# A change to a kernel

A Trainium2 kernel in raw Bass. Each change is traced through the code before it is run; then its result is given, and at the end why.

## The inputs

From the reference program:

~~~python
kernel_name = 'mk_adaln_d1_jaxref_r8_d071d9'
_drawn_inputs = setup_inputs
def setup_inputs(seed: int=0):
    np.random.seed(seed)
    _w = jnp.asarray
    def _L0_attn_setup():
        import jax, jax.numpy as jnp
        import numpy as np
        BLOCK_H = 32
        BLOCK_W = 32
        N_FEAT = 512
        K_FEAT = 512
        key = jax.random.key(seed)
        k1, k2, k3 = jax.random.split(key, 3)
        data = jax.random.normal(k1, (4, 128, K_FEAT), dtype=jnp.float32)
        weight = jax.random.normal(k2, (N_FEAT, K_FEAT), dtype=jnp.float32) * 0.02
        nb, kb = (N_FEAT // BLOCK_H, K_FEAT // BLOCK_W)
        block_pattern = jax.random.randint(k3, (nb, kb), 0, 2, dtype=jnp.int32)
        mask = jnp.repeat(jnp.repeat(block_pattern, BLOCK_H, axis=0), BLOCK_W, axis=1)
        return {'data': data, 'weight': weight, 'mask': mask}
    _L0_attn_in = _L0_attn_setup()
    def _L0_ffn_setup():
        import jax, jax.numpy as jnp
        import numpy as np
        HIDDEN = 512
        INTER = 1376
        SPARSITY = 0.5
        def _ternary_weight(key, out_dim, in_dim, sparsity):
            k_mask, k_sign = jax.random.split(key)
            nonzero = jax.random.bernoulli(k_mask, 1.0 - sparsity, (out_dim, in_dim))
            sign = jnp.where(jax.random.bernoulli(k_sign, 0.5, (out_dim, in_dim)), 1.0, -1.0)
            return (nonzero * sign).astype(jnp.float32)
        key = jax.random.key(seed)
        kx, kg, ku, kd, ksg, ksu, ksd = jax.random.split(key, 7)
        x = jax.random.normal(kx, (4, 256, HIDDEN), dtype=jnp.float32)
        Wg = _ternary_weight(kg, INTER, HIDDEN, SPARSITY)
        Wu = _ternary_weight(ku, INTER, HIDDEN, SPARSITY)
        Wd = _ternary_weight(kd, HIDDEN, INTER, SPARSITY)
        ag = jax.random.uniform(ksg, (INTER,), dtype=jnp.float32, minval=0.5, maxval=1.5) / np.sqrt(HIDDEN)
        au = jax.random.uniform(ksu, (INTER,), dtype=jnp.float32, minval=0.5, maxval=1.5) / np.sqrt(HIDDEN)
        ad = jax.random.uniform(ksd, (HIDDEN,), dtype=jnp.float32, minval=0.5, maxval=1.5) / np.sqrt(INTER)
        return {'x': x, 'Wg': Wg, 'Wu': Wu, 'Wd': Wd, 'ag': ag, 'au': au, 'ad': ad}
    _L0_ffn_in = _L0_ffn_setup()
    _L0_c = _w((lambda *s: np.random.randn(*s).astype(np.float32) * 0.05)(2, 512))
    _L0_wmod = _w((lambda *s: np.random.randn(*s).astype(np.float32) * 0.05)(512, 6 * 512) * 512 ** (-0.5))
    _d = {'L0_attn_data': _L0_attn_in['data'], 'L0_attn_weight': _L0_attn_in['weight'], 'L0_attn_mask': _L0_attn_in['mask'], 'L0_ffn_Wg': _L0_ffn_in['Wg'], 'L0_ffn_Wu': _L0_ffn_in['Wu'], 'L0_ffn_Wd': _L0_ffn_in['Wd'], 'L0_ffn_ag': _L0_ffn_in['ag'], 'L0_ffn_au': _L0_ffn_in['au'], 'L0_ffn_ad': _L0_ffn_in['ad'], 'L0_c': _L0_c, 'L0_wmod': _L0_wmod}
    _x0 = _d['L0_attn_data']
    _d['L0_attn_data'] = jax.random.normal(jax.random.fold_in(jax.random.key(seed), 1), (2, 512, 512), dtype=_x0.dtype)
    del _x0
    return _d
def setup_inputs(seed=0):
    import zlib
    import numpy as np
    out = dict(_drawn_inputs(seed))
    spreads = {}
    factors = {'L0_ffn_ag': 3.044, 'L0_ffn_au': 3.55, 'L0_ffn_ad': 3.581}
    for name, (base, spread) in spreads.items():
        noise = np.random.default_rng([zlib.crc32(name.encode()), seed]).standard_normal(out[name].shape)
        drawn = base * np.exp(spread * noise) if base else spread * noise
        out[name] = jnp.asarray(drawn.astype(out[name].dtype))
    for name, factor in factors.items():
        out[name] = (out[name] * factor).astype(out[name].dtype)
    return out
~~~

## The kernel

This version passes the check below. Parts that the changes do not touch are left out, as marked.

~~~python
from contextlib import ExitStack
import concourse.bass as bass
from concourse import mybir
F32 = mybir.dt.float32
F32R = mybir.dt.float32r
I32 = mybir.dt.int32
U16 = mybir.dt.uint16
U8 = mybir.dt.uint8
ALU = mybir.AluOpType
ACT = mybir.ActivationFunctionType
AX_X = mybir.AxisListType.X
P = 128
D = 512
KT = D // P
NB = 2
TT = 4
SEQ = TT * P
F = 1376
C = -(-F // P)
FT = F - (C - 1) * P
BLK = 32
NBLK = D // BLK
EPS = 1e-5
GATE_MIN = 0.25
STEPS = NB * C
WARM_UP = 18
BY_POOL = 6
H1_CHUNK = C + -NB * KT * SEQ // (3 * D)
LAG = 2
SHIFT = BLK + NB
CHECKS_AT = {0: 3, 2: 1, 3: 2}
GROUPS = [(0, 5), (5, C)]
GROUP_OF = [g for g, (a, b) in enumerate(GROUPS) for _ in range(a, b)]
def gu_bank(s, u):
    return 3 if (s, u) == (1, 1) else (2 * s + u + 2) % 3
def adaln_block(nc, x, att_w, att_mask, cond, mod_ln1, mod_ln2, mod_gate, w_gu, w_gu_tail, w_down,
                scales, scales_tail, down_scale, out):
    with ExitStack() as ctx:
        def sb(name, shape, dt=F32):
            return ctx.enter_context(nc.sbuf_tensor(name, shape, dt))
        def sem(name):
            return ctx.enter_context(nc.semaphore(name))
        xt = sb("xt", [P, NB * TT, D])
        xn = sb("xn", [P, TT, D])
        ht = sb("ht", [P, NB, KT, 2, SEQ], F32R)
        hbuf = sb("hbuf", [P, 2, SEQ])
# ... lines 47 to 54 left out
        junk = sb("junk", [P, 3 * D], U8)
        scal = sb("scal", [P, C, 2])
        adc = sb("adc", [P, KT])
        gcol = sb("gcol", [P, 2, KT, NB])
# ... lines 59 to 61 left out
        ident = sb("ident", [P, P])
# ... lines 63 to 68 left out
        modc = sb("modc", [P, 2, KT, 4])
        bns = sb("bns", [P, 2 * NB, TT, 6])
        mv = sb("mv", [P, 2 * NB, TT, 2])
        veps = sb("veps", [P, 2 * NB, TT])
        rstd = sb("rstd", [P, 2 * NB, TT])
        mhalf = sb("mhalf", [P, TT])
# ... lines 75 to 78 left out
        h1 = wffn[:, H1_CHUNK:C, :].rearrange("p c n -> p (c n)")[:, 0:NB * KT * SEQ]\
# ... lines 80 to 82 left out
        def raw_gu(c, u, k):
            return wffn[:, c, (u * KT + k) * P:(u * KT + k + 1) * P]
        def raw_d(c):
            return wffn[:, c, 2 * D:3 * D]
        def whi_d(s):
            return whi_dn[:, s % 3, :]
        bank = [ctx.enter_context(nc.psum_tensor(f"bank{i}", [P, D], F32)) for i in range(8)]
        d_cond = sem("d_cond")
        d_x = [sem(f"d_x{t}") for t in range(NB * TT)]
# ... lines 92 to 96 left out
        d_ffn = [sem(f"d_ffn{c}") for c in range(C)]
        d_small = sem("d_small")
        d_out = sem("d_out")
        zeroed = sem("zeroed")
        tail_zero = sem("tail_zero")
        ident_z = sem("ident_z")
# ... lines 103 to 108 left out
        cols_ok = sem("cols_ok")
        modc_ok = sem("modc_ok")
        gate_s = sem("gate_s")
        gate_a = sem("gate_a")
        gate_m = sem("gate_m")
        gcol_ok = sem("gcol_ok")
        gate_done = sem("gate_done")
        gate_ok = sem("gate_ok")
        msum_ok = sem("msum_ok")
        blk_done = sem("blk_done")
        keep_ok = sem("keep_ok")
        masked = sem("masked")
        bn_done = sem("bn_done")
        stats_ok = sem("stats_ok")
        veps_ok = sem("veps_ok")
        rstd_ok = sem("rstd_ok")
        xn_ok = sem("xn_ok")
        xt_done = sem("xt_done")
        h_ok = sem("h_ok")
        h_hi = sem("h_hi")
        h_lo = sem("h_lo")
        att_done = sem("att_done")
        att_read = sem("att_read")
        x1_ok = sem("x1_ok")
        checked = sem("checked")
        flagv_ok = sem("flagv_ok")
        flag_done = sem("flag_done")
        flag_ok = sem("flag_ok")
        wgu_hi = sem("wgu_hi")
        wd_hi = sem("wd_hi")
        gate_mm = sem("gate_mm")
# ... lines 140 to 142 left out
        in_hi = sem("in_hi")
        in_lo = sem("in_lo")
        down_mm = sem("down_mm")
        acc_mm = sem("acc_mm")
        acc_read = sem("acc_read")
        out_ok = sem("out_ok")
        out_last = sem("out_last")
        def wait_down(eng, s):
            if s % C == C - 1:
                eng.wait_ge(acc_mm, TT * (s // C + 1))
            else:
                eng.wait_ge(down_mm, s - s // C + 1)
        block = ctx.enter_context(nc.Block())
        @block.sync
        def _(sp):
            for t in range(TT):
                sp.dma_start(xt[:, t, :], x[t * P:(t + 1) * P, :]).then_inc(d_x[t], 16)
            def load_att(k):
                sp.dma_start(maskt[:, k, :], att_mask[k * P:(k + 1) * P, :]).then_inc(d_mask[k], 16)
                sp.dma_start(modw[:, k // 2, 2 * (k % 2):2 * (k % 2) + 2, :], mod_ln1[k])\
                  .then_inc(d_ln1[k], 16)
                sp.dma_start(awork[:, k, :], att_w[k * P:(k + 1) * P, :]).then_inc(d_att[k], 16)
            def load_x(t):
                sp.dma_start(xt[:, t, :], x[t * P:(t + 1) * P, :]).then_inc(d_x[t], 16)
            for k in range(KT):
                load_att(k)
            for t in range(TT, NB * TT):
                load_x(t)
            sp.dma_start(modw[:, 2, :, :], mod_gate[0]).then_inc(d_gate[0], 16)
            sp.wait_ge(rows_done, 2)
            sp.dma_start(modw[:, 0, :, :], mod_ln2[0]).then_inc(d_ln2[0], 16)
            for c in range(C):
                if c == H1_CHUNK:
                    sp.wait_ge(att_done, NB * TT)
                if c == 1:
                    sp.wait_ge(rows_done, 4)
                    sp.dma_start(modw[:, 1, :, :], mod_ln2[1]).then_inc(d_ln2[1], 16)
                if c < C - 1:
                    sp.dma_start(wffn[:, c, 0:2 * D], w_gu[c]).then_inc(d_ffn[c], 16)
                    sp.dma_start(raw_d(c), w_down[c * P:(c + 1) * P, :]).then_inc(d_ffn[c], 16)
                else:
                    sp.wait_ge(tail_zero, 1)
                    sp.dma_start(wffn[:, c, 0:2 * D].rearrange("p (n i) -> p n i", i=P)[:, :, 0:FT],
                                 w_gu_tail).then_inc(d_ffn[c], 16)
                    sp.dma_start(wffn[0:FT, c, 2 * D:3 * D], w_down[c * P:F, :])\
                      .then_inc(d_ffn[c], 16)
                if c == 4:
                    sp.wait_ge(rows_done, KT + 1)
                    sp.dma_start(modw[:, 2, :, :], mod_gate[1]).then_inc(d_gate[1], 16)
            for n in range(BY_POOL):
                sp.wait_ge(out_ok, n + 1)
                sp.dma_start(out[n * P:(n + 1) * P, :], xt[:, n, :]).then_inc(d_out, 16)
            sp.wait_ge(d_out, 16 * NB * TT)
        @block.gpsimd
        def _(pool):
            pool.memset(ident[:, :], 0.0).then_inc(ident_z, 1)
            pool.memset(mhalf[:, :], -0.5).then_inc(ident_z, 1)
            pool.wait_ge(ident_z, 2)
            pool.affine_select(out=ident[:, :], in_=ident[:, :], compare_op=ALU.not_equal, fill=1.0,
                               base=0, pattern=[[-1, P]], channel_multiplier=1).then_inc(ident_ok, 1)
            def inverse_deviation(q, half):
                two = slice(2 * half, 2 * half + 2)
                pool.wait_ge(stats_ok, TT * q + 2 * half + 2)
                pool.tensor_scalar(veps[:, q, two], mv[:, q, two, 1], EPS, None, ALU.add)\
                    .then_inc(veps_ok, 1)
                pool.wait_ge(veps_ok, 2 * q + half + 1)
                pool.tensor_tensor(rstd[:, q, two], veps[:, q, two], mhalf[:, 0:2], ALU.pow)\
                    .then_inc(rstd_ok, 1)
            def mask_weights(k):
                pool.wait_ge(d_att[k], 16)
                pool.wait_ge(keep_ok, k + 1)
                w = awork[:, k, :].rearrange("p (b i) -> p b i", i=BLK)
                pool.tensor_tensor(w, w, keep[:, k, :].unsqueeze(2).to_broadcast([P, NBLK, BLK]),
                                   ALU.mult).then_inc(masked, 1)
            def add_to_x(b, t):
                n = b * TT + t
                pool.wait_ge(att_read, n + 1)
                pool.tensor_tensor(xt[:, n, :], xt[:, n, :], xn[:, t, :], ALU.add).then_inc(x1_ok, 1)
            inverse_deviation(0, 0)
            inverse_deviation(0, 1)
            for k in range(KT):
                mask_weights(k)
            inverse_deviation(1, 0)
            inverse_deviation(1, 1)
            for b in range(NB):
                for t in range(TT):
                    add_to_x(b, t)
                inverse_deviation(2 + b, 0)
                inverse_deviation(2 + b, 1)
                if b == 0:
                    pool.wait_ge(att_done, NB * TT)
                    pool.memset(wffn[:, C - 1, :], 0.0).then_inc(tail_zero, 1)
            for n in range(BY_POOL):
                pool.wait_ge(acc_read, n + 1)
                pool.tensor_tensor(xt[:, n, :], xt[:, n, :], xn[:, n % TT, :], ALU.add)\
                    .then_inc(out_ok, 1)
        @block.scalar
        def _(act):
            act.dma_start(condt[:, :, :], cond).then_inc(d_cond, 16)
            act.dma_start(scal[:, 0:C - 1, :], scales).then_inc(d_small, 16)
            act.dma_start(adc[:, :], down_scale).then_inc(d_small, 16)
            act.wait_ge(zeroed, 2)
            act.dma_start(scal[0:FT, C - 1, :], scales_tail).then_inc(d_small, 16)
            act.wait_ge(d_cond, 16)
            act.wait_ge(zeroed, 3)
            act.activation(sc[:, :, :].rearrange("p j (i m) -> p j i m", m=SHIFT)[:, :, :, 0:NB],
                           condt[:, :, :].unsqueeze(2).to_broadcast([P, KT, KT, NB]), ACT.Silu)\
               .then_inc(silu_c, 1)
            ROWS_BANK = [6, 6, 6, 6, 6, 2, 2, 3]
            ROWS_SLOT = [0, 1, 0, 1, 2, 0, 1, 2]
            ROWS_LAST = {2: 0, 3: 1, 5: 2, 6: 3, 7: 4}
            def copy_rows(n):
                act.wait_ge(rows_done, n + 1)
                if n in ROWS_LAST:
                    act.wait_ge(cols_done, ROWS_LAST[n] + 1)
                act.activation(rows[:, ROWS_SLOT[n], :], bank[ROWS_BANK[n]][:, 0:P], ACT.Copy)\
                   .then_inc(rows_copied, 1)
            def copy_gate(n, src):
                act.wait_ge(gate_done, n + 1)
                act.wait_ge(msum_ok, KT)
                act.activation(gates[:, n, :], src[:, :], ACT.Copy).then_inc(gate_ok, 1)
            def modulate(n):
                q, k = divmod(n, KT)
                layer, b = divmod(q, NB)
                act.wait_ge(xt_done, n + 1)
                act.wait_ge(modc_ok, k + 1 if layer == 0 else KT + 1 + k // 2)
                if q < 2:
                    dst = h1[:, b, k, :]
                else:
                    dst = hbuf[:, n % 2, :]
                    if n >= 10:
                        act.wait_ge(h_lo, n - 9)
                src = bank[4 + n % 2] if q < 2 else bank[n % 2] if q == 2 else bank[3]
                act.activation(dst, src[:, :], ACT.Identity,
                               bias=modc[:, layer, k, 2 + b:3 + b],
                               scale=modc[:, layer, k, b:b + 1]).then_inc(h_ok, 1)
            def check_chunk(c):
                act.wait_ge(d_ffn[c], 32)
                if c == C - 1:
                    act.wait_ge(tail_zero, 1)
                if c:
                    act.wait_ge(checked, c)
                low = wffn[:, c, :].bitcast(U16).rearrange("p (n h) -> p n h", h=2)[:, :, 0]
                act.activation(junk[:, :], low, ACT.Copy, accum_out=chk[:, c:c + 1])\
                   .then_inc(checked, 1)
            def round_gu(s):
                act.wait_ge(d_ffn[s % C], 32)
                if s >= 2:
                    act.wait_ge(up_mm, s - 1)
                act.activation(whi_gu[:, s % 2, :], wffn[:, s % C, 0:2 * D], ACT.Copy)\
                   .then_inc(wgu_hi, 1)
            def round_d(s):
                if s >= 3:
                    wait_down(act, s - 3)
                act.activation(whi_d(s), raw_d(s % C), ACT.Copy).then_inc(wd_hi, 1)
            for k in range(KT):
                copy_rows(k)
                modulate(k)
            check_at = iter(range(C))
            copy_rows(4)
            modulate(4)
            modulate(5)
            copy_gate(0, bank[6])
            modulate(6)
            modulate(7)
            copy_gate(1, bank[7])
            check_chunk(next(check_at))
            copy_rows(5)
            check_chunk(next(check_at))
            copy_rows(6)
            for _ in range(3):
                check_chunk(next(check_at))
            round_gu(0)
            for n in range(8, 12):
                modulate(n)
            for s in range(STEPS):
                if s + 1 < STEPS:
# ... lines 320 to 324 left out
                if s == 0:
                    act.wait_ge(d_small, 48)
                if s >= 2:
                    act.wait_ge(inner_ok, s - 1)
                act.activation(silu_g[:, s % 2, :], bank[gu_bank(s, 0)][:, :], ACT.Silu,
                               scale=scal[:, s % C, 0:1]).then_inc(silu_ok, 1)
                round_d(s)
                if s > 0:
# ... lines 333 to 342 left out
            for n in range(BY_POOL, NB * TT):
                act.wait_ge(out_last, n - BY_POOL + 1)
                act.dma_start(out[n * P:(n + 1) * P, :], xt[:, n, :]).then_inc(d_out, 16)
        @block.vector
        def _(dve):
            dve.memset(blkones[:, :], 0.0).then_inc(zeroed, 1)
            dve.memset(scal[:, C - 1, :], 0.0).then_inc(zeroed, 1)
            dve.memset(sc[:, :, :], 0.0).then_inc(zeroed, 1)
            dve.memset(oneplus[:, :], 0.0).then_inc(zeroed, 1)
            dve.wait_ge(zeroed, 4)
            for g in range(P // BLK):
                s = slice(g * BLK, (g + 1) * BLK)
                dve.memset(blkones[s, s], 1.0).then_inc(consts_ok, 1)
            dve.memset(onecol[:, :], 1.0).then_inc(consts_ok, 1)
            ones = oneplus[:, :].rearrange("p (g v b) -> p g v b", g=2, v=2)[:, :, 0, :]
            dve.memset(ones, 1.0).then_inc(consts_ok, 1)
            def stats(q, t):
                n = q * TT + t
                if q < 2:
                    dve.wait_ge(d_x[n], 16)
                else:
                    dve.wait_ge(x1_ok, n - NB * TT + 1)
                dve.bn_stats(bns[:, q, t, :], xt[:, n % (NB * TT), :]).then_inc(bn_done, 1)
                dve.wait_ge(bn_done, n + 1)
                dve.bn_aggr(mv[:, q, t, :], bns[:, q, t, :]).then_inc(stats_ok, 1)
            def normalise(q, tiles=range(TT)):
                if q:
                    dve.wait_ge(xt_done, TT * q)
                if q >= 2:
                    dve.wait_ge(x1_ok, TT * (q - 1))
                for t in tiles:
                    if t % 2 == 0:
                        dve.wait_ge(rstd_ok, 2 * q + t // 2 + 1)
                        dve.wait_ge(stats_ok, TT * q + t + 2)
                    dve.tensor_scalar(xn[:, t, :], xt[:, q % NB * TT + t, :], mv[:, q, t, 0:1],
                                      rstd[:, q, t:t + 1], ALU.subtract, ALU.mult).then_inc(xn_ok, 1)
            def sum_mask(k):
                dve.wait_ge(d_mask[k], 16)
                dve.tensor_reduce(msum[:, k, :], maskt[:, k, :].rearrange("p (b i) -> p b i", i=BLK),
                                  AX_X, ALU.add).then_inc(msum_ok, 1)
            def keep_blocks(k):
                dve.wait_ge(blk_done, k + 1)
                dve.tensor_scalar(keep[:, k, :], bank[7][:, 0:NBLK], 0.0, None, ALU.is_gt)\
                   .then_inc(keep_ok, 1)
            def sum_columns(use, count, src):
                dve.wait_ge(cols_done, use + 1)
                part = src[:, 0:P].rearrange("p (j r) -> p r j", r=BLK)[:, 0:count * NB, :]
                dve.tensor_reduce(colv[:, use, 0:count, :].rearrange("p i b -> p (i b)"), part, AX_X, ALU.add)\
                   .then_inc(cols_ok, 1)
                dve.wait_ge(cols_ok, use + 1)
            def mod_columns(n):
                use = n if n < KT else n + 1
                count = 2 if n < KT else KT
                sum_columns(use, count, bank[7 if n < KT else 7 - n])
                dve.wait_ge(consts_ok, 6)
                dst = modc[:, 0, n, :] if n < KT else \
                    modc[:, 1, 2 * (n - KT):2 * (n - KT) + 2, :].rearrange("p k v -> p (k v)")
                dve.tensor_tensor(dst, colv[:, use, 0:count, :].rearrange("p i b -> p (i b)"),
                                  oneplus[:, 0:count * NB], ALU.add).then_inc(modc_ok, 1)
            def split(n):
                b, k = divmod(n - NB * KT, KT)
                i = n - NB * KT + 1
                dve.wait_ge(h_ok, n + 1)
                dve.tensor_copy(ht[:, b, k, 0, :], hbuf[:, n % 2, :]).then_inc(h_hi, 1)
                dve.wait_ge(h_hi, i)
                dve.tensor_tensor(ht[:, b, k, 1, :], hbuf[:, n % 2, :],
                                  ht[:, b, k, 0, :].bitcast(F32), ALU.subtract).then_inc(h_lo, 1)
            def guard_gate(layer, src):
                use = KT if layer == 0 else 2 * KT - 1
                sum_columns(use, KT, src)
                g = colv[:, use, :, :]
                half_sign, gate = gscr[:, layer, :, :], gcol[:, layer, :, :]
                dve.tensor_scalar(half_sign, g, 0.0, 0.5, ALU.is_ge, ALU.subtract)\
                   .then_inc(gate_s, 1)
                dve.wait_ge(gate_s, layer + 1)
                dve.scalar_tensor_tensor(gate, half_sign, 2.0, g, ALU.mult, ALU.mult)\
                   .then_inc(gate_a, 1)
                dve.wait_ge(gate_a, layer + 1)
                dve.scalar_tensor_tensor(gate, gate, GATE_MIN, half_sign, ALU.max, ALU.mult)\
                   .then_inc(gate_m, 1)
                if layer == 1:
                    dve.wait_ge(gate_m, 2)
                    dve.wait_ge(d_small, 48)
                    dve.tensor_tensor(gate, gate, adc[:, :].unsqueeze(2).to_broadcast([P, KT, NB]),
                                      ALU.mult).then_inc(gcol_ok, 1)
            def gate_linear(b, t):
                n = b * TT + t
                dve.wait_ge(att_done, n + 1)
                dve.wait_ge(gate_ok, b + 1)
                dve.wait_ge(xt_done, TT * NB + TT * b)
                if b:
                    dve.wait_ge(x1_ok, TT)
                dve.scalar_tensor_tensor(xn[:, t, :], bank[4 * b + t][:, :], 2.0, gates[:, b, :],
                                         ALU.mult, ALU.mult).then_inc(att_read, 1)
            def flag_vector(g):
                a, z = GROUPS[g]
                dve.wait_ge(checked, z)
                dve.tensor_reduce(flagv[:, g:g + 1], chk[:, a:z], AX_X, ALU.max)\
                   .then_inc(flagv_ok, 1)
            def read_flag(g):
                dve.wait_ge(flag_done, g + 1)
                dve.tensor_scalar(flags[0:1, g:g + 1], bank[3][0:1, 0:1], 0.0, None, ALU.is_gt)\
                   .then_inc(flag_ok, 1)
            def ffn_inner(s):
                c = s % C
                if s == 0:
                    dve.wait_ge(d_small, 48)
                dve.wait_ge(up_mm, s + 1)
                dve.wait_ge(silu_ok, s + 1)
                if s >= 2:
                    dve.wait_ge(in_lo, s - 1)
                dve.scalar_tensor_tensor(inner[:, s % 2, :], bank[gu_bank(s, 1)][:, :],
                                         scal[:, c, 1:2], silu_g[:, s % 2, :],
                                         ALU.mult, ALU.mult).then_inc(inner_ok, 1)
                dve.wait_ge(inner_ok, s + 1)
# ... lines 458 to 461 left out
                dve.wait_ge(in_hi, s + 1)
                dve.tensor_tensor(lo, inner[:, s % 2, :], hi.bitcast(F32), ALU.subtract)\
                   .then_inc(in_lo, 1)
            def gate_ffn(b, t):
                n = b * TT + t
                dve.wait_ge(acc_mm, n + 1)
                dve.wait_ge(gate_ok, NB + b + 1)
                dve.wait_ge(xt_done, 4 * TT)
                if b:
                    dve.wait_ge(out_ok, TT)
                dve.scalar_tensor_tensor(xn[:, t, :], bank[4 + t][:, :], 2.0, gates[:, 2 + b, :],
                                         ALU.mult, ALU.mult).then_inc(acc_read, 1)
            for t in range(TT):
                stats(0, t)
            normalise(0, (0, 1))
            sum_mask(0)
            normalise(0, (2, 3))
            keep_blocks(0)
            mod_columns(0)
            sum_mask(1)
            keep_blocks(1)
            mod_columns(1)
            sum_mask(2)
            keep_blocks(2)
            sum_mask(3)
            mod_columns(2)
            keep_blocks(3)
            stats(1, 0)
            stats(1, 1)
            mod_columns(3)
            stats(1, 2)
            stats(1, 3)
            normalise(1)
            guard_gate(0, bank[7])
            for t in range(TT):
                gate_linear(0, t)
            for t in range(TT):
                stats(2, t)
            mod_columns(4)
            normalise(2)
            mod_columns(5)
            flag_vector(0)
            read_flag(0)
            for n in range(8, 12):
                split(n)
            for s in range(STEPS):
# ... lines 508 to 514 left out
                if s == 0:
                    stats(3, 0)
                    stats(3, 1)
                if s == 1:
                    stats(3, 2)
                    stats(3, 3)
                if s == 2:
                    normalise(3)
                if s == 3:
                    guard_gate(1, bank[3])
# ... lines 525 to 537 left out
        def _(pe):
            def mod_rows(n, count, src, dst):
                if n == 0:
                    pe.wait_ge(silu_c, 1)
                for i in range(count):
                    for j in range(KT):
                        last = pe.matmul(dst[BLK * j:BLK * (j + 1), 0:P], sc[:, j, i * BLK:(i + 1) * BLK],
                                         src(j)[:, i * P:(i + 1) * P], start=(i == 0), stop=(i == count - 1))
                last.then_inc(rows_done, 1)
            def rows_ln1(k):
                pe.wait_ge(d_ln1[k], 16)
                if k:
                    pe.wait_ge(rows_copied, k)
                m = modw[:, k // 2, 2 * (k % 2):2 * (k % 2) + 2, :].rearrange("p a n -> p (a n)")
                mod_rows(k, 2, lambda j: m[:, j * (D // 2):(j + 1) * (D // 2)], bank[6])
            def columns(slot, dst):
                pe.transpose(dst[:, 0:P], rows[:, slot, :], ident[:, :]).then_inc(cols_done, 1)
            def columns_ln1(k):
                pe.wait_ge(rows_copied, k + 1)
                pe.wait_ge(keep_ok, k + 1)
                columns(k % 2, bank[7])
            def mask_blocks(k):
                pe.wait_ge(msum_ok, k + 1)
                pe.wait_ge(consts_ok, 6)
                if k:
                    pe.wait_ge(modc_ok, k)
                pe.matmul(bank[7][:, 0:NBLK], blkones[:, :], msum[:, k, :], start=True, stop=True)\
                  .then_inc(blk_done, 1)
            def transposes(n):
                q, k = divmod(n, KT)
                dst = bank[4 + n % 2] if q < 2 else bank[n % 2] if q == 2 else bank[3]
                if k == 0:
                    pe.wait_ge(xn_ok, TT * (q + 1))
                if q == 2 and k < 2:
                    pe.wait_ge(att_read, k + 1)
                elif q == 3:
                    pe.wait_ge(h_ok, n)
                elif n >= 2:
                    pe.wait_ge(h_ok, n - 1)
                for t in range(TT):
                    last = pe.transpose(dst[:, t * P:(t + 1) * P], xn[:, t, k * P:(k + 1) * P],
                                        ident[:, :])
                last.then_inc(xt_done, 1)
            def linear(b, k, t):
                if t == 0:
                    pe.wait_ge(h_ok, TT * b + k + 1)
                    if b == 0:
                        pe.wait_ge(masked, k + 1)
                if b == 1 and k == 0:
                    if t < 2:
                        pe.wait_ge(h_ok, 7 + t)
                    else:
                        pe.wait_ge(gate_ok, t - 1)
                last = pe.matmul(bank[4 * b + t][:, :], h1[:, b, k, t * P:(t + 1) * P],
                                 awork[:, k, :], start=(k == 0), stop=(k == KT - 1))
                if k == KT - 1:
                    last.then_inc(att_done, 1)
            def gate_all(layer, b, dst):
                for k in range(KT):
                    last = pe.transpose(dst[:, k * P:(k + 1) * P],
                                        gcol[:, layer, k, b:b + 1].to_broadcast([P, P]),
                                        ident[:, :])
                last.then_inc(gate_done, 1)
            def flag_sum(g):
                pe.wait_ge(flagv_ok, g + 1)
                pe.matmul(bank[3][0:1, 0:1], flagv[:, g:g + 1], onecol[:, :], start=True, stop=True)\
                  .then_inc(flag_done, 1)
            general = []
            def load_flag(g):
                pe.wait_ge(flag_ok, g + 1)
                general.append(pe.value_load(flags[0:1, g:g + 1], min_val=0, max_val=1))
            def gate_up_product(s, u, k, part, native):
                b, c = divmod(s, C)
                w = whi_gu[:, s % 2, (u * KT + k) * P:(u * KT + k + 1) * P]
                h = ht[:, b, k, part, :]
                if native:
                    w, h = raw_gu(c, u, k), h.bitcast(F32)
                return pe.matmul(bank[gu_bank(s, u)][:, :], w, h, start=(k == 0 and part == 0),
                                 stop=(k == KT - 1 and part == 1))
            def gate_up_first():
                pe.wait_ge(wgu_hi, 1)
                pe.wait_ge(modc_ok, KT + 2)
                pe.wait_ge(h_ok, 11)
                def products(native):
                    for k in range(KT):
                        for part in range(2):
                            pe.wait_ge(h_lo if part else h_hi, k + 1)
                            for u in range(2):
                                last = gate_up_product(0, u, k, part, native)
                                if k == KT - 1 and part == 1:
                                    last.then_inc(up_mm if u else gate_mm, 1)
                with pe.If(general[0]):
                    products(True)
                with pe.Else():
                    products(False)
            def gate_up(s):
                b, c = divmod(s, C)
                pe.wait_ge(wgu_hi, s + 1)
                def products(native):
                    for u, done in ((0, gate_mm), (1, up_mm)):
                        if u == 1 and s > 1:
                            pe.wait_ge(silu_ok, s)
                        for k in range(KT):
                            if c == 0 and u == 0:
                                pe.wait_ge(h_lo, TT * b + k + 1)
                            for part in range(2):
                                last = gate_up_product(s, u, k, part, native)
                        last.then_inc(done, 1)
                if s == 1:
                    pe.wait_ge(h_ok, 12)
                else:
                    pe.wait_ge(inner_ok, s - 1)
# ... lines 650 to 653 left out
            def down_product(s, t, native):
# ... lines 655 to 662 left out
                if c == C - 1:
                    last.then_inc(acc_mm, 1)
                elif t == TT - 1:
                    last.then_inc(down_mm, 1)
            def down(s):
                b, c = divmod(s, C)
# ... lines 669 to 681 left out
            def down_last():
# ... lines 683 to 685 left out
                def products(native):
                    for i, (s, t) in enumerate([(o, 0), (a, 0), (o, 1), (a, 1), (o, 2), (z, 0),
                                                (z, 1), (a, 2), (z, 2), (o, 3), (a, 3), (z, 3)]):
                        if i == 5:
                            pe.wait_ge(in_lo, z + 1)
                            pe.wait_ge(wd_hi, z + 1)
                        down_product(s, t, native)
                with pe.If(general[-1]):
                    products(True)
                with pe.Else():
                    products(False)
            def gate_rows():
                pe.wait_ge(d_gate[0], 16)
                pe.wait_ge(rows_copied, KT)
                mod_rows(4, KT, lambda j: modw[:, 2, j, :], bank[6])
            def gate_columns():
                pe.wait_ge(rows_copied, KT + 1)
                pe.wait_ge(modc_ok, KT)
                columns(2, bank[7])
            def gate_first(b):
                pe.wait_ge(gate_m, 1)
                gate_all(0, b, bank[6 + b])
            pe.wait_ge(ident_ok, 1)
            for _ in range(WARM_UP):
                pe.matmul(bank[0][:, 0:P], ident[:, :], ident[:, :], start=True, stop=True)
            rows_ln1(0)
            mask_blocks(0)
            columns_ln1(0)
            transposes(0)
            transposes(1)
            mask_blocks(1)
            rows_ln1(1)
            between = {
                (0, 0): [lambda: columns_ln1(1)],
                (0, 2): [lambda: mask_blocks(2), lambda: transposes(2)],
                (0, 3): [lambda: rows_ln1(2)],
                (1, 0): [lambda: columns_ln1(2)],
                (1, 1): [lambda: mask_blocks(3), lambda: rows_ln1(3)],
                (1, 2): [lambda: transposes(3)],
                (1, 3): [lambda: columns_ln1(3)],
                (2, 3): [gate_rows],
                (3, 0): [lambda: transposes(4), gate_columns],
                (3, 1): [lambda: transposes(5)],
                (3, 2): [lambda: gate_first(0), lambda: transposes(6)],
                (3, 3): [lambda: transposes(7), lambda: gate_first(1)],
            }
            for k in range(KT):
                for t in range(TT):
                    linear(0, k, t)
                    for more in between.get((k, t), []):
                        more()
            for k in range(KT):
                for t in range(TT):
                    linear(1, k, t)
                    if (k, t) == (0, 3):
                        pe.wait_ge(d_ln2[0], 16)
                        pe.wait_ge(att_read, 3)
                        mod_rows(5, KT, lambda j: modw[:, 0, j, :], bank[2])
                    if (k, t) == (1, 1):
                        pe.wait_ge(rows_copied, 6)
                        pe.wait_ge(att_read, 4)
                        columns(0, bank[3])
                        pe.wait_ge(d_ln2[1], 16)
                        mod_rows(6, KT, lambda j: modw[:, 1, j, :], bank[2])
                    if (k, t) == (1, 3):
                        pe.wait_ge(rows_copied, 7)
# ... lines 752 to 755 left out
                    if (k, t) == (2, 3):
                        pe.wait_ge(modc_ok, KT + 1)
                        flag_sum(0)
                    if (k, t) == (3, 0):
# ... lines 760 to 763 left out
            for s in range(STEPS):
# ... lines 765 to 784 left out
                if s == 10:
                    pe.wait_ge(h_ok, 4 * TT)
                    gate_all(1, 0, bank[3])
                if s == 11:
# ... lines 789 to 791 left out
def kernel(L0_attn_data, L0_attn_weight, L0_attn_mask, L0_ffn_Wg, L0_ffn_Wu, L0_ffn_Wd, L0_ffn_ag,
# ... lines 793 to 796 left out
    def c_(a):
        return np.ascontiguousarray(a)
# ... lines 799 to 801 left out
    wmod = np.asarray(L0_wmod).reshape(KT, P, 6, D)
    def ln_weights(scale, shift):
        w = wmod[:, :, [scale, shift], :].reshape(KT, P, 2, KT, P)
        return w.transpose(3, 1, 0, 2, 4)
# ... lines 806 to 826 left out
    args = [nc.dram_tensor(f"in_{name}", a.shape, mybir.dt.from_np(a.dtype), kind="ExternalInput").ap()
            for name, a in arrays.items()]
    args.append(nc.dram_tensor("out_0", (NB * SEQ, D), F32, kind="ExternalOutput").ap())
# ... lines 830 to 833 left out
~~~

## The check

Each version is built for the chip and then run in the instruction-level simulator with its race detector on. The run must end, and the outputs must be finite and agree with the reference within bounds. A version can fail by a data race, a semaphore race, a deadlock, NaN or inf, wrong values, a read of memory that it has not written, or a refusal by the build. The simulator fills memory that was never written with NaN and refuses most reads of bytes that still belong to an earlier tile. The race detector takes semaphore waits and drains, with what follows from them, as order. Queue order serves between TensorE's matmuls and transposes, except in the row-tile case below; on another engine it does not order a compute instruction's write after an earlier compute instruction's read, whatever the distance. It also counts as data races, when nothing orders them, two engines on one PSUM bank and 32-partition quadrant, reads included; two matmuls from different row tiles of one tiling mode into one bank and quadrant; and two Pool instructions in which different Q7 cores both read or both write the same 16 partitions, the cores being counted from each operand's start partition. A wait on an engine's compute instruction covers its earlier compute instructions. Most reads of SBUF or PSUM bytes last written under another tensor's name are refused, padding included.

## Change 1, to the kernel above

~~~diff
--- before.py
+++ after.py
@@ -23,7 +23,8 @@
 EPS = 1e-5
 GATE_MIN = 0.25
 STEPS = NB * C
-WARM_UP = 18
+WARM_UP = 14
+FIRST = 2
 BY_POOL = 6
 H1_CHUNK = C + -NB * KT * SEQ // (3 * D)
 LAG = 2
@@ -123,7 +124,9 @@
         veps_ok = sem("veps_ok")
         rstd_ok = sem("rstd_ok")
         xn_ok = sem("xn_ok")
+        xt_first = sem("xt_first")
         xt_done = sem("xt_done")
+        h_first = sem("h_first")
         h_ok = sem("h_ok")
         h_hi = sem("h_hi")
         h_lo = sem("h_lo")
@@ -152,11 +155,13 @@
                 eng.wait_ge(acc_mm, TT * (s // C + 1))
             else:
                 eng.wait_ge(down_mm, s - s // C + 1)
+        def deviations(q, t):
+            if q == 0:
+                return 1 if t < 2 else t
+            return 3 + 2 * (q - 1) + t // 2 + 1
         block = ctx.enter_context(nc.Block())
         @block.sync
         def _(sp):
-            for t in range(TT):
-                sp.dma_start(xt[:, t, :], x[t * P:(t + 1) * P, :]).then_inc(d_x[t], 16)
             def load_att(k):
                 sp.dma_start(maskt[:, k, :], att_mask[k * P:(k + 1) * P, :]).then_inc(d_mask[k], 16)
                 sp.dma_start(modw[:, k // 2, 2 * (k % 2):2 * (k % 2) + 2, :], mod_ln1[k])\
@@ -164,11 +169,20 @@
                 sp.dma_start(awork[:, k, :], att_w[k * P:(k + 1) * P, :]).then_inc(d_att[k], 16)
             def load_x(t):
                 sp.dma_start(xt[:, t, :], x[t * P:(t + 1) * P, :]).then_inc(d_x[t], 16)
-            for k in range(KT):
+            for t in range(FIRST):
+                load_x(t)
+            load_att(0)
+            for t in range(FIRST, TT):
+                load_x(t)
+            for k in range(1, KT):
                 load_att(k)
             for t in range(TT, NB * TT):
                 load_x(t)
             sp.dma_start(modw[:, 2, :, :], mod_gate[0]).then_inc(d_gate[0], 16)
+            sp.dma_start(scal[:, 0:C - 1, :], scales).then_inc(d_small, 16)
+            sp.dma_start(adc[:, :], down_scale).then_inc(d_small, 16)
+            sp.wait_ge(zeroed, 2)
+            sp.dma_start(scal[0:FT, C - 1, :], scales_tail).then_inc(d_small, 16)
             sp.wait_ge(rows_done, 2)
             sp.dma_start(modw[:, 0, :, :], mod_ln2[0]).then_inc(d_ln2[0], 16)
             for c in range(C):
@@ -200,13 +214,13 @@
             pool.wait_ge(ident_z, 2)
             pool.affine_select(out=ident[:, :], in_=ident[:, :], compare_op=ALU.not_equal, fill=1.0,
                                base=0, pattern=[[-1, P]], channel_multiplier=1).then_inc(ident_ok, 1)
-            def inverse_deviation(q, half):
-                two = slice(2 * half, 2 * half + 2)
-                pool.wait_ge(stats_ok, TT * q + 2 * half + 2)
-                pool.tensor_scalar(veps[:, q, two], mv[:, q, two, 1], EPS, None, ALU.add)\
+            def inverse_deviation(q, a, z):
+                tiles = slice(a, z)
+                pool.wait_ge(stats_ok, TT * q + z)
+                pool.tensor_scalar(veps[:, q, tiles], mv[:, q, tiles, 1], EPS, None, ALU.add)\
                     .then_inc(veps_ok, 1)
-                pool.wait_ge(veps_ok, 2 * q + half + 1)
-                pool.tensor_tensor(rstd[:, q, two], veps[:, q, two], mhalf[:, 0:2], ALU.pow)\
+                pool.wait_ge(veps_ok, deviations(q, z - 1))
+                pool.tensor_tensor(rstd[:, q, tiles], veps[:, q, tiles], mhalf[:, 0:z - a], ALU.pow)\
                     .then_inc(rstd_ok, 1)
             def mask_weights(k):
                 pool.wait_ge(d_att[k], 16)
@@ -218,17 +232,19 @@
                 n = b * TT + t
                 pool.wait_ge(att_read, n + 1)
                 pool.tensor_tensor(xt[:, n, :], xt[:, n, :], xn[:, t, :], ALU.add).then_inc(x1_ok, 1)
-            inverse_deviation(0, 0)
-            inverse_deviation(0, 1)
-            for k in range(KT):
+            inverse_deviation(0, 0, 2)
+            mask_weights(0)
+            inverse_deviation(0, 2, 3)
+            inverse_deviation(0, 3, 4)
+            for k in range(1, KT):
                 mask_weights(k)
-            inverse_deviation(1, 0)
-            inverse_deviation(1, 1)
+            inverse_deviation(1, 0, 2)
+            inverse_deviation(1, 2, 4)
             for b in range(NB):
                 for t in range(TT):
                     add_to_x(b, t)
-                inverse_deviation(2 + b, 0)
-                inverse_deviation(2 + b, 1)
+                inverse_deviation(2 + b, 0, 2)
+                inverse_deviation(2 + b, 2, 4)
                 if b == 0:
                     pool.wait_ge(att_done, NB * TT)
                     pool.memset(wffn[:, C - 1, :], 0.0).then_inc(tail_zero, 1)
@@ -239,10 +255,6 @@
         @block.scalar
         def _(act):
             act.dma_start(condt[:, :, :], cond).then_inc(d_cond, 16)
-            act.dma_start(scal[:, 0:C - 1, :], scales).then_inc(d_small, 16)
-            act.dma_start(adc[:, :], down_scale).then_inc(d_small, 16)
-            act.wait_ge(zeroed, 2)
-            act.dma_start(scal[0:FT, C - 1, :], scales_tail).then_inc(d_small, 16)
             act.wait_ge(d_cond, 16)
             act.wait_ge(zeroed, 3)
             act.activation(sc[:, :, :].rearrange("p j (i m) -> p j i m", m=SHIFT)[:, :, :, 0:NB],
@@ -295,7 +307,19 @@
                 if s >= 3:
                     wait_down(act, s - 3)
                 act.activation(whi_d(s), raw_d(s % C), ACT.Copy).then_inc(wd_hi, 1)
-            for k in range(KT):
+            def modulate_first(a, z, src, transposed, count, done):
+                act.wait_ge(transposed, count)
+                act.wait_ge(modc_ok, 1)
+                cols = slice(a * P, z * P)
+                act.activation(h1[:, 0, 0, cols], src[:, cols], ACT.Identity,
+                               bias=modc[:, 0, 0, 2:3], scale=modc[:, 0, 0, 0:1]).then_inc(done, 1)
+            copy_rows(0)
+            modulate_first(0, 2, bank[4], xt_first, 1, h_first)
+            modulate_first(2, 3, bank[5], xt_first, 2, h_first)
+            copy_rows(1)
+            modulate_first(3, 4, bank[4], xt_done, 1, h_ok)
+            modulate(1)
+            for k in range(2, KT):
                 copy_rows(k)
                 modulate(k)
             check_at = iter(range(C))
@@ -371,9 +395,8 @@
                 if q >= 2:
                     dve.wait_ge(x1_ok, TT * (q - 1))
                 for t in tiles:
-                    if t % 2 == 0:
-                        dve.wait_ge(rstd_ok, 2 * q + t // 2 + 1)
-                        dve.wait_ge(stats_ok, TT * q + t + 2)
+                    dve.wait_ge(rstd_ok, deviations(q, t))
+                    dve.wait_ge(stats_ok, TT * q + t + 1)
                     dve.tensor_scalar(xn[:, t, :], xt[:, q % NB * TT + t, :], mv[:, q, t, 0:1],
                                       rstd[:, q, t:t + 1], ALU.subtract, ALU.mult).then_inc(xn_ok, 1)
             def sum_mask(k):
@@ -471,26 +494,27 @@
                     dve.wait_ge(out_ok, TT)
                 dve.scalar_tensor_tensor(xn[:, t, :], bank[4 + t][:, :], 2.0, gates[:, 2 + b, :],
                                          ALU.mult, ALU.mult).then_inc(acc_read, 1)
-            for t in range(TT):
-                stats(0, t)
+            stats(0, 0)
+            stats(0, 1)
+            sum_mask(0)
             normalise(0, (0, 1))
-            sum_mask(0)
-            normalise(0, (2, 3))
             keep_blocks(0)
             mod_columns(0)
+            stats(0, 2)
+            stats(0, 3)
+            normalise(0, (2, 3))
             sum_mask(1)
             keep_blocks(1)
             mod_columns(1)
             sum_mask(2)
+            sum_mask(3)
             keep_blocks(2)
-            sum_mask(3)
             mod_columns(2)
+            stats(1, 0)
             keep_blocks(3)
-            stats(1, 0)
-            stats(1, 1)
+            for t in range(1, TT):
+                stats(1, t)
             mod_columns(3)
-            stats(1, 2)
-            stats(1, 3)
             normalise(1)
             guard_gate(0, bank[7])
             for t in range(TT):
@@ -563,6 +587,13 @@
                     pe.wait_ge(modc_ok, k)
                 pe.matmul(bank[7][:, 0:NBLK], blkones[:, :], msum[:, k, :], start=True, stop=True)\
                   .then_inc(blk_done, 1)
+            def transposes_first(a, z, dst, done):
+                pe.wait_ge(xn_ok, z)
+                if a == 3:
+                    pe.wait_ge(h_first, 1)
+                for t in range(a, z):
+                    last = pe.transpose(dst[:, t * P:(t + 1) * P], xn[:, t, 0:P], ident[:, :])
+                last.then_inc(done, 1)
             def transposes(n):
                 q, k = divmod(n, KT)
                 dst = bank[4 + n % 2] if q < 2 else bank[n % 2] if q == 2 else bank[3]
@@ -574,15 +605,19 @@
                     pe.wait_ge(h_ok, n)
                 elif n >= 2:
                     pe.wait_ge(h_ok, n - 1)
+                elif n == 1:
+                    pe.wait_ge(h_first, 2)
                 for t in range(TT):
                     last = pe.transpose(dst[:, t * P:(t + 1) * P], xn[:, t, k * P:(k + 1) * P],
                                         ident[:, :])
                 last.then_inc(xt_done, 1)
             def linear(b, k, t):
-                if t == 0:
+                if (b, k) == (0, 0) and t < 3:
+                    pe.wait_ge(h_first, 1 if t < 2 else 2)
+                elif t == 0 or (b, k) == (0, 0):
                     pe.wait_ge(h_ok, TT * b + k + 1)
-                    if b == 0:
-                        pe.wait_ge(masked, k + 1)
+                if b == 0 and t == 0:
+                    pe.wait_ge(masked, k + 1)
                 if b == 1 and k == 0:
                     if t < 2:
                         pe.wait_ge(h_ok, 7 + t)
@@ -708,26 +743,24 @@
             pe.wait_ge(ident_ok, 1)
             for _ in range(WARM_UP):
                 pe.matmul(bank[0][:, 0:P], ident[:, :], ident[:, :], start=True, stop=True)
+            mask_blocks(0)
             rows_ln1(0)
-            mask_blocks(0)
+            transposes_first(0, 2, bank[4], xt_first)
             columns_ln1(0)
-            transposes(0)
-            transposes(1)
-            mask_blocks(1)
-            rows_ln1(1)
             between = {
-                (0, 0): [lambda: columns_ln1(1)],
-                (0, 2): [lambda: mask_blocks(2), lambda: transposes(2)],
-                (0, 3): [lambda: rows_ln1(2)],
-                (1, 0): [lambda: columns_ln1(2)],
-                (1, 1): [lambda: mask_blocks(3), lambda: rows_ln1(3)],
-                (1, 2): [lambda: transposes(3)],
-                (1, 3): [lambda: columns_ln1(3)],
-                (2, 3): [gate_rows],
-                (3, 0): [lambda: transposes(4), gate_columns],
+                (0, 1): [lambda: transposes_first(2, 3, bank[5], xt_first), lambda: rows_ln1(1),
+                         lambda: transposes_first(3, 4, bank[4], xt_done)],
+                (0, 2): [lambda: mask_blocks(1), lambda: transposes(1), lambda: columns_ln1(1)],
+                (1, 0): [lambda: transposes(2), lambda: rows_ln1(2)],
+                (1, 1): [lambda: mask_blocks(2)],
+                (1, 2): [lambda: columns_ln1(2)],
+                (1, 3): [lambda: mask_blocks(3), lambda: rows_ln1(3)],
+                (2, 0): [lambda: transposes(3)],
+                (2, 1): [lambda: columns_ln1(3)],
+                (3, 0): [lambda: transposes(4), gate_rows],
                 (3, 1): [lambda: transposes(5)],
-                (3, 2): [lambda: gate_first(0), lambda: transposes(6)],
-                (3, 3): [lambda: transposes(7), lambda: gate_first(1)],
+                (3, 2): [gate_columns, lambda: transposes(6)],
+                (3, 3): [lambda: gate_first(0), lambda: transposes(7), lambda: gate_first(1)],
             }
             for k in range(KT):
                 for t in range(TT):
~~~

### Trace

**1. The diff, hunk by hunk.**
- Constants: `WARM_UP` goes from 18 to 14 and `FIRST = 2` is new.
- Semaphores: `xt_first` and `h_first` are new. The helper `deviations(q, t)` is new.
- SP: x tiles 0 and 1, then `load_att(0)`, x tiles 2 and 3, then the rest. The three `d_small` DMAs arrive here, the last of them behind `zeroed` 2.
- Pool: `inverse_deviation(q, a, z)` replaces halves. q=0 uses three calls, the others two. `mask_weights(0)` moves up.
- ACT: it loses the `d_small` DMAs. `modulate(0)` becomes three `modulate_first` calls on banks 4, 5 and 4.
- DVE: `normalise` waits per tile, and the early order changes.
- PE: `transposes_first` is new, waits in `transposes` and `linear` change, and the opening and `between` are reordered over banks 4 to 7.

**2. SP loads.** Tiles 0..3 are each loaded once by `load_x`, tiles 4..7 follow, and `load_att` covers 0 and 1..3. `scal[0:FT, C - 1, :]` lands on bytes that DVE memsets. DVE's second increment of `zeroed` is that memset, and `sp.wait_ge(zeroed, 2)` precedes the DMA. The other two DMAs touch `scal[:, 0:C-1]` and `adc`, disjoint from the memset. Readers wait for `d_small` 48, the sum of three full increments, so no partial count is used. Could SP block here? The DVE memsets wait for nothing. `rows_done` 2 needs only `d_ln1[0..1]` and ACT's copies, already fed. This closes.

**3. Deviation counts.** Pool's `rstd_ok` runs: (0,0,2)→1, (0,2,3)→2, (0,3,4)→3, (1,0,2)→4, (1,2,4)→5, then 6, 7 and 8, 9. `deviations` gives q=0: 1, 1, 2, 3; q=1: 3+0+0+1=4 and 5; q=2: 6, 7; q=3: 8, 9. They agree, and `veps_ok` uses the same numbers with z-1. Pool's `stats_ok` wait is `TT * q + z`: 2, 3, 4, 6, 8, which matches completed tiles. Shapes for z-a=1 are [P,1] for `veps`, `rstd`, `mhalf[:, 0:1]`. All are SBUF operands, legal for GpSimd, and both Pool operations keep all 128 partitions, so each core stays on its own 16. `mhalf` was waited for through `ident_z` 2.

**4. DVE statistics.** `stats` uses `bn_done` n+1, so n must go 0, 1, 2, … in order. The new order is 0, 1, 2, 3, then 4, 5, 6, 7 around `keep_blocks(3)`: monotone. `normalise` for tile t waits `stats_ok` ≥ TT*q+t+1, which covers DVE's own write of `mv`. The Trainium skill's VectorE page says a same-engine read after write needs such a wait, and it is present. `rstd` comes behind `rstd_ok`.

**5. Bank 4.** PE `transposes_first(0, 2, bank[4], xt_first)` makes `xt_first` 1. ACT reads columns 0:256 after `xt_first` 1 and sets `h_first` 1. Does the tile 3 transpose into bank 4 collide with that read? `if a == 3: pe.wait_ge(h_first, 1)` stands before it. It makes `xt_done` 1. ACT reads columns 384:512 and sets `h_ok` 1. `transposes(2)` into bank 4 waits `h_ok` 1. `transposes(4)` waits `h_ok` 3. Ordered.

**6. Bank 5.** `transposes_first(2, 3, bank[5], xt_first)` makes 2. ACT reads 256:384 after 2 and sets `h_first` 2. `transposes(1)` rewrites bank 5 under `elif n == 1: pe.wait_ge(h_first, 2)`. `transposes(3)` waits `h_ok` 2, which is `modulate(1)`. ACT never reads columns that a first transpose left unwritten.

**7. xn and h1.** `transposes(1)` has k=1 and no `xn_ok` wait. PE already waited for `xn_ok` 4 in the tile 3 transpose, which precedes it at (0,1). `normalise(1)` overwrites `xn` after `xt_done` 4, set by `transposes(3)`, with all earlier PE reads ahead of it. `linear(0,0,t)` reads h1 columns t*128: t=0,1 behind `h_first` 1, t=2 behind 2, t=3 behind `h_ok` 1. These match the three writes. `masked` k+1 is still awaited at t=0 for every k.

**8. Bank 7.** The sequence is mask_blocks(0), keep, columns(0) behind `keep_ok` 1, `mod_columns(0)`, then mask_blocks(1) at (0,2) behind `modc_ok` 1, columns(1) behind `keep_ok` 2. mask_blocks(2) at (1,1) waits `modc_ok` 2, columns(2) at (1,2) waits `keep_ok` 3, mask_blocks(3) at (1,3) waits `modc_ok` 3, columns(3) at (2,1) waits `keep_ok` 4. `gate_columns` waits `modc_ok` 4, and `gate_first(1)` follows `gate_m` 1. DVE reads and PE writes alternate strictly.

**9. Bank 6 and rows.** rows_ln1(k) waits `rows_copied` k, `gate_rows` waits 4, `gate_first(0)` comes after `gate_columns` waited 5. Slots: copy 2 waits `cols_done` 1 and copy 3 waits 2, slot 2 is fresh for copy 4. Numbering of `rows_done` keeps gate rows at 5, so SP's reload of `modw` stays right.

**10. Is there a cycle in the opening?** PE's mask_blocks(0) needs `msum_ok` 1, which DVE gives before its first normalise. rows_ln1(0) needs Silu. The first transpose needs `xn_ok` 2, given by DVE after Pool's first call. columns(0) needs `rows_copied` 1, which is ACT's first action. DVE then produces `modc_ok` 1, and ACT sets `h_first` 1. Pool masks 0 on `keep_ok` 1 before needing `stats_ok` 3, and DVE reaches stats 2 without waiting for Pool. At (0,1), PE needs `xn_ok` 3 and 4, given by DVE after Pool calls 2 and 3. linear(0,0,2) needs `h_first` 2, available. mask_blocks(1) needs `msum_ok` 2. transposes(1) then needs nothing new. columns(1) needs `rows_copied` 2, which ACT performs after `h_first` 2, with `rows_done` 2 already issued. No cycle.

**11. Middle and end of the k loop.** linear(0,0,3) needs `h_ok` 1: its transpose was issued at (0,1). linear(0,1,0) needs `h_ok` 2: `xt_done` 2 and `modc_ok` 2, with columns(1) issued. ACT then needs `rows_done` 3 and `xt_done` 3, both from (1,0). linear(0,2,0) needs `h_ok` 3, hence `modc_ok` 3, whose columns(2) is at (1,2). columns(3) needs `rows_copied` 4, and ACT reaches it after `modulate(2)`. `keep_blocks(3)` follows `stats(1,0)`, which needs only x. linear(0,3,0) needs `masked` 4 and `h_ok` 4, with `transposes(3)` and columns(3) issued. transposes(4) needs `xn_ok` 8, which depends on Pool's calls for q=1 and `xt_done` 4. ACT's copy_rows(4) needs `gate_rows` at (3,0), before `modulate(4)`. transposes(5) needs only `h_ok` 4; transposes(6) needs 5. `gate_first(0)` precedes transposes(7), and ACT's `copy_gate(0)` sits before `modulate(6)`; transposes(7) needs `h_ok` 6, already set by `modulate(5)`. Everything advances.

**12. After the opening.** linear(1,0,t) waits `h_ok` 7 and 8 for banks 4 and 5, and `gate_ok` 1 and 2 for 6 and 7. `gate_linear` waits `xt_done` 8, whose total is unchanged: one from the tile 3 transpose plus seven. The left-out down, ffn_inner and gate_up lines are not altered, and the counters they could share keep their totals. Fewer warm-ups write only bank 0, which `linear(0,0,0)` restarts with start=True.

**13. Weighing.** No fault was met. The riskiest new access is PE's transpose of tile 3 into bank 4 beside ACT's read of that bank, closed by `pe.wait_ge(h_first, 1)`. Next is `transposes(1)` in bank 5, closed by `pe.wait_ge(h_first, 2)`. The forecast is that the version passes.

Verdict before the run: it passes the check (chance of passing: 94 in 100).

### Result

The version passed the check. It also gave the right result on a Trainium2 chip.

## Why change 1 passed

A near version failed with a data race:

~~~text
PsumBankConflict: PSUM bank conflict (core 0): PE WRITE(bank4) and the earlier Activation READ(bank4) both use PSUM bank 4, partitions 0-31, and nothing orders them: the earlier instruction is Activation instruction #5 and engine PE is only synchronized with Activation instructions through #4.
Prior Instruction I-219 : ACT Activation wait:S[modc_ok]>=1 out=[dt.float32@wffn_set+12544:[[16896, 128], [1, 128]]] in=[dt.float32@bank4_set+256:[[512, 128], [1, 128]], dt.float32@modc_set+2:[[32, 128], [1, 1]], dt.float32@modc_set:[[32, 128], [1, 1]], 0] func=ActivationFunctionType.Identity  update:S[h_first]++1
[cut]
~~~

From that version to this one:

~~~diff
--- before.py
+++ after.py
@@ -308,15 +308,15 @@
                     wait_down(act, s - 3)
                 act.activation(whi_d(s), raw_d(s % C), ACT.Copy).then_inc(wd_hi, 1)
-            def modulate_first(a, z, transposed, count, done):
+            def modulate_first(a, z, src, transposed, count, done):
                 act.wait_ge(transposed, count)
                 act.wait_ge(modc_ok, 1)
                 cols = slice(a * P, z * P)
-                act.activation(h1[:, 0, 0, cols], bank[4][:, cols], ACT.Identity,
+                act.activation(h1[:, 0, 0, cols], src[:, cols], ACT.Identity,
                                bias=modc[:, 0, 0, 2:3], scale=modc[:, 0, 0, 0:1]).then_inc(done, 1)
             copy_rows(0)
-            modulate_first(0, 2, xt_first, 1, h_first)
-            modulate_first(2, 3, xt_first, 2, h_first)
+            modulate_first(0, 2, bank[4], xt_first, 1, h_first)
+            modulate_first(2, 3, bank[5], xt_first, 2, h_first)
             copy_rows(1)
-            modulate_first(3, 4, xt_done, 1, h_ok)
+            modulate_first(3, 4, bank[4], xt_done, 1, h_ok)
             modulate(1)
             for k in range(2, KT):
@@ -588,11 +588,11 @@
                 pe.matmul(bank[7][:, 0:NBLK], blkones[:, :], msum[:, k, :], start=True, stop=True)\
                   .then_inc(blk_done, 1)
-            def transposes_first(k, tiles, done=None):
-                pe.wait_ge(xn_ok, tiles[-1] + 1)
-                for t in tiles:
-                    last = pe.transpose(bank[4 + k][:, t * P:(t + 1) * P], xn[:, t, k * P:(k + 1) * P],
-                                        ident[:, :])
-                if done is not None:
-                    last.then_inc(done, 1)
+            def transposes_first(a, z, dst, done):
+                pe.wait_ge(xn_ok, z)
+                if a == 3:
+                    pe.wait_ge(h_first, 1)
+                for t in range(a, z):
+                    last = pe.transpose(dst[:, t * P:(t + 1) * P], xn[:, t, 0:P], ident[:, :])
+                last.then_inc(done, 1)
             def transposes(n):
                 q, k = divmod(n, KT)
@@ -606,4 +606,6 @@
                 elif n >= 2:
                     pe.wait_ge(h_ok, n - 1)
+                elif n == 1:
+                    pe.wait_ge(h_first, 2)
                 for t in range(TT):
                     last = pe.transpose(dst[:, t * P:(t + 1) * P], xn[:, t, k * P:(k + 1) * P],
@@ -744,12 +746,10 @@
             mask_blocks(0)
             rows_ln1(0)
-            transposes_first(0, (0, 1), xt_first)
-            transposes_first(1, (0, 1))
+            transposes_first(0, 2, bank[4], xt_first)
             columns_ln1(0)
             between = {
-                (0, 1): [lambda: transposes_first(0, (2,), xt_first), lambda: rows_ln1(1),
-                         lambda: transposes_first(0, (3,), xt_done)],
-                (0, 2): [lambda: mask_blocks(1), lambda: transposes_first(1, (2, 3), xt_done),
-                         lambda: columns_ln1(1)],
+                (0, 1): [lambda: transposes_first(2, 3, bank[5], xt_first), lambda: rows_ln1(1),
+                         lambda: transposes_first(3, 4, bank[4], xt_done)],
+                (0, 2): [lambda: mask_blocks(1), lambda: transposes(1), lambda: columns_ln1(1)],
                 (1, 0): [lambda: transposes(2), lambda: rows_ln1(2)],
                 (1, 1): [lambda: mask_blocks(2)],
~~~

The place that broke in the near version is bank 4 while block 0's first transposed column is built. In the near version tiles 2 and 3 both went to bank 4. ACT read columns 256:384 of it under `xt_first` 2 and set `h_first` 2, while PE, having waited only for `h_first` 1 in `linear(0,0,0)`, wrote tile 3 into the same bank. The message shows this pair: the prior read is at `bank4_set+256` and updates `h_first`, and PE is synchronized only through Activation instruction #4. Different columns do not help. The check's rule and the Trainium skill's PSUM page both go by bank and quadrant.

Here tile 2 goes to bank 5 through `transposes_first(2, 3, bank[5], xt_first)` and `modulate_first(2, 3, bank[5], xt_first, 2, h_first)`. The only bank 4 read before tile 3 is that of tiles 0 and 1, which `h_first` 1 covers. The printed `if a == 3` wait repeats what `linear(0,0,0)` already waited for, so the move to bank 5 is the cure. Bank 5 is rewritten by `transposes(1)` only after `h_first` 2, which `linear(0,0,2)` also waits for. Removing either repeated wait is not run.

The trace in hindsight. Steps 5 and 6 decided it: they pair each `modulate_first` read of banks 4 and 5 with the PE write after it.

Step 10 says of `rows_copied` 1, "which is ACT's first action". ACT first issues the `condt` DMA and the Silu activation, so `copy_rows(0)` comes third. No cycle follows from that. The same step says that DVE reaches stats 2 "without waiting for Pool". Before `stats(0, 2)` DVE runs `normalise(0, (0, 1))`, which waits for `rstd_ok` 1 from Pool's first call. Pool makes that call before `mask_weights(0)`, so no cycle follows here either.

Step 2 says that `rows_done` 2 "needs only `d_ln1[0..1]` and ACT's copies". `rows_ln1(1)` now stands at (0, 1), behind `linear(0, 0, 0)` and the tile 2 transpose, so it also needs `h_first` 1, `masked` 1 and `xn_ok` 3. SP issues the loads behind these before its `rows_done` wait, so SP still does not block.

Step 13 names `pe.wait_ge(h_first, 1)` as the closing line. The order holds, but `linear(0,0,0)` had already waited for 1, and the bank 5 placement does the work.

The other counts recount as stated. No step rests on left-out lines, though step 12 only notes that they are unaltered. The simulator pass settles the opening's freedom from deadlock, and the chip gave the right result.

To carry over. When a PSUM tile's producer and reader are split into column pieces, pair every reader's piece with the next PE write to that bank, whatever the columns, and check that the count waited for covers the last such read and not just the first; if it does not, a separate bank for the piece removes the pair.
